# A change to a kernel

A Trainium2 kernel in raw Bass. Each change is traced through the code before it is run; then its result is given, and at the end why.

## The inputs

From the reference program:

~~~python
kernel_name = 'mk_decoder_postln_d2_seqx_r8_b80cb1'
~~~

The reference program's inputs, by name, type and shape:

~~~text
x: float32 [8, 128, 256]
ctx_2048: float32 [8, 128, 256]
L0_attn_qkv_w: float32 [768, 256]
L0_attn_qkv_b: float32 [768]
L0_attn_gate_w: float32 [256, 256]
L0_attn_gate_b: float32 [256]
L0_attn_proj_w: float32 [256, 256]
L0_attn_proj_b: float32 [256]
L0_attn_norm_w: float32 [256]
L0_xattn_ssm_kernel: float32 [16, 256]
L0_xattn_D: float32 [16]
L0_ffn_gate_weight: float32 [8, 256]
L0_ffn_gate_up_weights: float32 [8, 352, 256]
L0_ffn_down_weights: float32 [8, 256, 176]
L0_ffn_shared_gate_up: float32 [704, 256]
L0_ffn_shared_down: float32 [256, 352]
L1_attn_Wq: float32 [256, 2048]
L1_attn_bq: float32 [2048]
L1_attn_Wk: float32 [256, 128]
L1_attn_bk: float32 [128]
L1_attn_Wv: float32 [256, 128]
L1_attn_bv: float32 [128]
L1_attn_Wo: float32 [2048, 256]
L1_attn_bo: float32 [256]
L1_xattn_Wq: float32 [256, 256]
L1_xattn_Wk: float32 [256, 256]
L1_xattn_Wv: float32 [256, 256]
L1_ffn_Wr: float32 [256, 1]
L1_ffn_br: float32 [1]
L1_ffn_W1: float32 [256, 1024]
L1_ffn_b1: float32 [1024]
L1_ffn_W2: float32 [1024, 256]
L1_ffn_b2: float32 [256]
~~~

## The kernel

This version passes the check below. Parts that the changes do not touch are left out, as marked.

~~~python
from contextlib import ExitStack
import numpy as np
import concourse.bass as bass
from concourse import mybir
ALU = mybir.AluOpType
ACT = mybir.ActivationFunctionType
AX = mybir.AxisListType
F32 = mybir.dt.float32
BF16 = mybir.dt.bfloat16
U32 = mybir.dt.uint32
I32 = mybir.dt.int32
P = 128
B, T, C = 8, 128, 256
KC = C // P
PAIRS = B // 2
LN_EPS = 1e-5
RMS_EPS = 1e-6
QMAX = 127.0
TINY = 1e-5
ROUND = 12582912.0
H0, D0 = 16, 16
HS, DS = 16, 8
NE, FE = 8, 176
FSH = 352
NF = NE * FE + FSH
NFT = -(-NF // P)
H1, D1 = 16, 128
H2, D2 = 32, 8
DFF = 1024
NFF = DFF // P
TOPK = 16
PAD = 32
CONSTS = {"ident": 128, "ones": 128, "before": 128, "iota": 128, "causal": 128, "cos": 128,
          "sin": 128, "minus_half": 64, "rms_eps": 64, "ln_eps": 1,
          "euler": 8, "first_slot": 8}
CONST_AT = {}
# ... lines 37 to 40 left out
NCONST = _at
def build(nc, a):
    ctx = ExitStack()
    with ctx:
        def sb(name, shape, dt=F32):
            return ctx.enter_context(nc.sbuf_tensor(name, shape, dt))
        def sem(name):
            return ctx.enter_context(nc.semaphore(name))
        def rows(name, n):
            return a[name].rearrange("(o n) -> o n", o=1).broadcast_to([P, n])
        PS = ctx.enter_context(nc.psum_tensor("PS", [P, 8, 512], F32))
        def bank(p, k):
            return PS[:, 4 * p + k, :]
        X = sb("X", [P, B, C])
# ... lines 55 to 64 left out
        CT = sb("CT", [P, 2, KC, P])
# ... lines 66 to 74 left out
        Y = big[:, :].rearrange("p (l b n) -> p l b n", l=2, b=B)
        off = [0]
        def late(n):
            off[0] += n
            return big[:, off[0] - n:off[0]]
# ... lines 80 to 92 left out
        assert off[0] <= 16384
        Xc = sb("Xc", [P, 2, C])
        R = sb("R", [P, 2, C])
        XT = sb("XT", [P, 2, KC, P])
        WK = [sb(f"WK{i}", [P, 2, 2048]) for i in range(4)]
# ... lines 98 to 119 left out
        def cst(name, n=None):
            lo, hi = CONST_AT[name]
            return const[:, lo:hi if n is None else lo + n]
        ident = cst("ident")
        ones = cst("ones")
# ... lines 125 to 129 left out
        x_in = [sem(f"x_in{p}") for p in range(2)]
        x_free = [sem(f"x_free{p}") for p in range(2)]
        stats = sem("stats")
        normed = sem("normed")
        ctx_in = [sem(f"ctx_in{p}") for p in range(2)]
        toep_in = [sem(f"toep_in{p}") for p in range(2)]
        conv_w, conv_kv, conv_half, conv_mm, conv_out = (sem(n) for n in ("conv_w", "conv_kv", "conv_half", "conv_mm", "conv_out"))
        names = {
            "A": "xq xqT xqT_sb qkv deq qk_hi sub exp pv_lo pv_hi att ss rms xq2 xq2T xq2T_sb y",
            "B": "xT g o",
            "C": "xT xT_sb lg dl ex cw gu silu act aT aT_sb y",
            "D": "xT xT_sb kv kvb q qb rot half qkT qkT_sb s max exp rsum pn pT pT_sa pT_sv o o_sa o_sv y",
            "E": "xT xT_sb qkv sq pad qkT qkT_sb s exp oT oT_sb o",
            "F": "rest logit diag row rank keep ew esum w pick gath gath_sb up gelu down ol pickT pickT_sb back resid stats rstd out",
        }
        S = {f"{stage}_{n}": sem(f"{stage}_{n}") for stage, text in names.items() for n in text.split()}
        def nth(j, p, per=1, k=1, before=0):
            return j * (2 * per) + (p * per + k + before)
        def staggered(eng, turn):
            turn((0, 0), None)
            turn((0, 1), (0, 0))
            with eng.Fori(1, PAIRS) as j:
                turn((j, 0), (j - 1, 1))
                turn((j, 1), (j, 0))
            turn(None, (PAIRS - 1, 1))
        w = WK[0][:, :, :].rearrange("p a b -> p (a b)")
        F = {"diag": w[:, 0:1024].rearrange("p (b n) -> p b n", b=B),
# ... lines 157 to 170 left out
        HEADS_A_TURN = HS // PAIRS
        toep = WK[3][:, :, 1280:1536]
        def conv_kv_tile(c, l):
            return WK[0][:, c % 2, 1024 + l * 512:1536 + l * 512]
        def head(j, c, before=0):
            return j * HEADS_A_TURN + (c + 1 + before)
        def conv_products(eng, j, c, l):
            h = ctxT[:, :, l, :].rearrange("p b (h i) -> p b h i", i=DS)[:, :, j * HEADS_A_TURN + c, :]
            out = conv_kv_tile(c, l).rearrange("p (b i k) -> p b i k", b=B, i=DS)
            return eng.tensor_tensor(out, h.unsqueeze(3).broadcast_to([P, B, DS, DS]),
                                     h.unsqueeze(2).broadcast_to([P, B, DS, DS]), ALU.mult)
        def qk_products(eng, p, half):
            qkv = WK[0][:, p, 0:3 * C].rearrange("p (n h d) -> p n h d", n=3, h=H0)
            hs = slice(half * H0 // 2, (half + 1) * H0 // 2)
            return eng.tensor_tensor(WK[1 + half][:, p, :].rearrange("p (h g d) -> p h g d", h=H0 // 2, g=H0),
                                     qkv[:, 0, hs, :].unsqueeze(2).broadcast_to([P, H0 // 2, H0, D0]),
                                     qkv[:, 1, :, :].unsqueeze(1).broadcast_to([P, H0 // 2, H0, D0]), ALU.mult)
        def pv_products(eng, p, half):
            e = probs(p).rearrange("p (h g) -> p h g", h=H0)
            v = WK[0][:, p, 2 * C:3 * C].rearrange("p (g d) -> p d g", g=H0)
            hs = slice(half * H0 // 2, (half + 1) * H0 // 2)
            return eng.tensor_tensor(WK[1 + half][:, p, :].rearrange("p (h d g) -> p h d g", h=H0 // 2, d=D0),
                                     e[:, hs, :].unsqueeze(2).broadcast_to([P, H0 // 2, D0, H0]),
                                     v.unsqueeze(1).broadcast_to([P, H0 // 2, D0, H0]), ALU.mult)
        def probs(p):
            return WK[3][:, p, 0:H0 * H0]
        def PT3(p, i):
            return WK[2][:, p, i * 512:(i + 1) * 512]
        late2 = gu_w[:, :, :].rearrange("p k n -> p (k n)")
        def ET(p, i):
            return late2[:, (4 * p + i) * 512:(4 * p + i + 1) * 512]
        def OT(p):
            return late2[:, 4096 + p * 1024:4096 + (p + 1) * 1024]
        def VP(p):
            return WK[3][:, p, 0:H2 * PAD].rearrange("p (h d) -> p h d", d=PAD)
        block = ctx.enter_context(nc.Block())
        @block.sync
        def _(sp):
# ... lines 209 to 215 left out
            for p in range(2):
                sp.sem_inc(x_free[p], 1)
            for s in range(5):
                if s == 1:
# ... lines 220 to 234 left out
                with sp.Fori(PAIRS * s + 1, PAIRS * (s + 1) + 1) as n:
                    for p in range(2):
                        b = n * 2 + (p - 2 * PAIRS * s - 2)
                        if s:
                            sp.wait_ge(normed, n * 2 + (p - 2 * PAIRS * s - 2 + 1 + B * (s - 1) + 2))
                            src = X[:, b, :]
                        else:
                            src = a["x"][b, :, :]
                        sp.wait_ge(x_free[p], n)
                        sp.dma_start(Xc[:, p, :], src).then_inc(x_in[p], 16)
                        if s == 0 and p == 1:
                            for c in range(HEADS_A_TURN):
# ... lines 247 to 257 left out
        def _(pool):
            pool.sem_inc(normed, 2)
            def norm_tail(j, p, s):
                pool.wait_ge(stats, nth(j, p, before=B * s))
                pool.tensor_tensor(ve[:, p, :], mv[:, p, 1:2], cst("ln_eps"), ALU.add)
                pool.drain()
                pool.tensor_tensor(rstd[:, p, :], ve[:, p, :], cst("minus_half", 1), ALU.pow)
                pool.drain()
                pool.tensor_scalar(R[:, p, :], R[:, p, :], mv[:, p, 0:1], rstd[:, p, :], ALU.subtract, ALU.mult)
                pool.drain()
                pool.tensor_copy(X[:, j * 2 + p, :], R[:, p, :]).then_inc(normed, 1)
            pool.wait_ge(const_in, 48)
            def conv_heads(j, cs):
                for c in cs:
                    pool.wait_ge(conv_mm, head(j, c))
                    conv_products(pool, j, c, 0)
                    conv_products(pool, j, c, 1).then_inc(conv_kv, 1)
# ... lines 275 to 297 left out
            def rotate_half(j, p):
                q = WK[0][:, p, :].rearrange("p (h t d) -> p h t d", h=H1, t=2)
                o = WK[1][:, p, :].rearrange("p (h t d) -> p h t d", h=H1, t=2)
                sin = cst("sin").rearrange("p (t d) -> p t d", t=2)
                for i in range(4):
                    pool.wait_ge(S["D_qb"], nth(j, p, 4, i + 1))
                    hs = slice(4 * i, 4 * i + 4)
                    for t in range(2):
                        last = pool.tensor_tensor(o[:, hs, t, :], q[:, hs, 1 - t, :],
                                                  sin[:, t:t + 1, :].broadcast_to([P, 4, D1 // 2]), ALU.mult)
                    last.then_inc(S["D_half"], 1)
            def divide(j, p):
                e = WK[1][:, p, :].rearrange("p (h k) -> p h k", h=H1)
                for i in range(4):
                    hs = slice(4 * i, 4 * i + 4)
                    pool.wait_ge(S["D_rsum"], nth(j, p, 4, i + 1))
                    pool.tensor_tensor(e[:, hs, :], e[:, hs, :], rec[:, p, hs].unsqueeze(2).broadcast_to([P, 4, T]), ALU.mult)\
                        .then_inc(S["D_pn"], 1)
            def turn(new, old):
                if old:
                    divide(*old)
                if new:
                    rotate_half(*new)
                if old:
                    norm_tail(*old, 3)
# ... lines 323 to 331 left out
        def _(dve):
            def ln_stats(j, p, s):
                dve.drain()
                dve.bn_stats(st[:, p, :], R[:, p, :])
                dve.drain()
                dve.bn_aggr(mv[:, p, :], st[:, p, :]).then_inc(stats, 1)
            def r_free(j, p, s):
                dve.wait_ge(normed, nth(j, p, before=B * s))
            def quantise(j, p, src, scale, wcol):
                dve.tensor_reduce(sm[:, p, scale:scale + 1], src, AX.X, ALU.max, apply_absolute_value=True)
                dve.drain()
                dve.tensor_scalar(sm[:, p, scale:scale + 1], sm[:, p, scale:scale + 1], TINY, None, ALU.max)
                dve.drain()
                dve.reciprocal(sm[:, p, 3:4], sm[:, p, scale:scale + 1])
                dve.tensor_scalar(sm[:, p, scale + 1:scale + 2], sm[:, p, scale:scale + 1], wsc[:, wcol:wcol + 1],
                                  1.0 / QMAX, ALU.mult, ALU.mult)
                dve.drain()
                dve.tensor_scalar(XN_q[:, p, :], src, sm[:, p, 3:4], QMAX, ALU.mult, ALU.mult)
                dve.drain()
                return dve.tensor_scalar(xq[:, p, :], XN_q[:, p, :], ROUND, -ROUND, ALU.add, ALU.add)
# ... lines 352 to 362 left out
            def conv_taps(j, cs):
                for c in cs:
                    dve.wait_ge(toep_in[c % 2], j * 32 + (16 * (c // 2) + 16))
                    dve.scalar_tensor_tensor(toep[:, c % 2, 0:P], ident, d_skip[:, bass.ds(j * HEADS_A_TURN + c, 1)],
                                             toep[:, c % 2, 0:P], ALU.mult, ALU.add).then_inc(conv_w, 1)
            with dve.Fori(0, PAIRS) as j:
                for p in range(2):
                    dve.wait_ge(x_in[p], j * 16 + 16)
                    quantise(j, p, Xc[:, p, :], 0, 2).then_inc(S["A_xq"], 1)
                for p in range(2):
                    dve.wait_ge(S["A_qkv"], nth(j, p))
# ... lines 374 to 402 left out
                for p in range(2):
                    att = WK[3][:, p, 512:512 + C]
                    dve.wait_ge(S["A_att"], nth(j, p))
                    dve.tensor_tensor(att.rearrange("p (h d) -> p h d", d=D0),
                                      bank(p, 1)[:, 0:C].rearrange("p (h d) -> p h d", d=D0),
                                      rec[:, p, 0:H0].unsqueeze(2).broadcast_to([P, H0, D0]), ALU.mult)
                    dve.drain()
                    dve.tensor_tensor_reduce(XN_q[:, p, :], att, att, 1.0 / C, RMS_EPS, ALU.mult, ALU.add, sm[:, p, 4:5])\
                        .then_inc(S["A_ss"], 1)
                for p in range(2):
                    att = WK[3][:, p, 512:512 + C]
                    dve.wait_ge(S["A_rms"], nth(j, p))
                    dve.scalar_tensor_tensor(att, att, rms[:, p, 0:1], norm_w, ALU.mult, ALU.mult)
                    dve.drain()
                    quantise(j, p, att, 5, 3).then_inc(S["A_xq2"], 1)
                for p in range(2):
                    dve.wait_ge(S["A_y"], nth(j, p))
                    r_free(j, p, 0)
                    dve.scalar_tensor_tensor(R[:, p, :], bank(p, 2)[:, 0:C], sm[:, p, 6:7], proj_b, ALU.mult, ALU.add)
                    dve.drain()
                    dve.tensor_tensor(R[:, p, :], R[:, p, :], Xc[:, p, :], ALU.add).then_inc(x_free[p], 1)
                    ln_stats(j, p, 0)
            dve.wait_ge(conv_out, 2 + 2 * HS)
            with dve.Fori(0, PAIRS) as j:
# ... lines 427 to 434 left out
                for p in range(2):
                    dve.wait_ge(S["B_o"], nth(j, p))
                    r_free(j, p, 1)
                    dve.tensor_tensor(R[:, p, :], bank(p, 1)[:, 0:C], Xc[:, p, :], ALU.add).then_inc(x_free[p], 1)
                    ln_stats(j, p, 1)
            NU = NE + 1
            with dve.Fori(0, PAIRS) as j:
# ... lines 442 to 464 left out
                for p in range(2):
                    for e in range(NU):
                        dve.wait_ge(S["C_silu"], nth(j, p, NU, e + 1))
                        if e < NE:
                            i = dve.scalar_tensor_tensor(WK[1][:, p, e * FE:(e + 1) * FE], WK[0][:, p, e * FE:(e + 1) * FE],
                                                         cw[:, p, e:e + 1], bank(p, e % 4)[:, FE:2 * FE], ALU.mult, ALU.mult)
                        else:
                            i = dve.tensor_tensor(WK[1][:, p, NE * FE:NF], WK[0][:, p, NE * FE:NF],
                                                  bank(p, 1)[:, 0:FSH], ALU.mult)
                        i.then_inc(S["C_act"], 1)
                for p in range(2):
                    dve.wait_ge(S["C_y"], nth(j, p))
                    r_free(j, p, 2)
                    dve.tensor_tensor(R[:, p, :], bank(p, 0)[:, 0:C], Xc[:, p, :], ALU.add).then_inc(x_free[p], 1)
                    ln_stats(j, p, 2)
            dve.wait_ge(w3_in, 96)
            def bias(j, p):
# ... lines 482 to 493 left out
                dve.tensor_tensor(k[:, 0:D1], k[:, 0:D1], kt, ALU.add)
                r_free(j, p, 3)
                dve.tensor_tensor(R[:, p, :], Xc[:, p, :], bo, ALU.add).then_inc(x_free[p], 1)
                for i in range(4):
                    dve.wait_ge(S["D_q"], nth(j, p, 4, i + 1))
                    dve.tensor_tensor(q[:, i * 512:(i + 1) * 512], bank(p, (i + 1) % 4), bq[:, i * 512:(i + 1) * 512],
                                      ALU.add).then_inc(S["D_qb"], 1)
            def rotate(j, p, chunks):
                for i in chunks:
                    q = WK[0][:, p, i * 512:(i + 1) * 512]
                    dve.wait_ge(S["D_half"], nth(j, p, 4, i + 1))
                    dve.tensor_tensor(q.rearrange("p (h d) -> p h d", d=D1), q.rearrange("p (h d) -> p h d", d=D1),
                                      cst("cos").unsqueeze(1).broadcast_to([P, 4, D1]), ALU.mult)
                    dve.drain()
                    dve.tensor_tensor(q, q, WK[1][:, p, i * 512:(i + 1) * 512], ALU.add).then_inc(S["D_rot"], 1)
            def row_max(j, p):
                for i in range(4):
                    hs = slice(4 * i, 4 * i + 4)
                    dve.wait_ge(S["D_s"], nth(j, p, 4, i + 1))
                    dve.tensor_reduce(mx[:, p, hs], bank(p, (i + 1) % 4).rearrange("p (g t) -> p g t", g=4), AX.X, ALU.max)
                    dve.drain()
                    dve.tensor_scalar(nmx[:, p, hs], mx[:, p, hs], -(D1 ** -0.5), None, ALU.mult).then_inc(S["D_max"], 1)
            def one_over_sum(j, p):
                for i in range(4):
                    hs = slice(4 * i, 4 * i + 4)
                    dve.wait_ge(S["D_exp"], nth(j, p, 4, i + 1))
                    dve.reciprocal(rec[:, p, hs], msq[:, p, hs]).then_inc(S["D_rsum"], 1)
            def copy_pT(j, p):
                for i in range(2, 4):
                    dve.wait_ge(S["D_pT"], nth(j, p, 4, i + 1))
                    dve.tensor_copy(PT3(p, i), bank(p, (i + 1) % 4)).then_inc(S["D_pT_sv"], 1)
            def copy_o(j, p):
                for i in range(2, 4):
                    dve.wait_ge(S["D_o"], nth(j, p, 4, i + 1))
                    dve.tensor_copy(WK[0][:, p, i * 512:(i + 1) * 512], bank(p, (i + 1) % 4)).then_inc(S["D_o_sv"], 1)
            def residual(j, p):
                dve.wait_ge(S["D_y"], nth(j, p))
                dve.tensor_tensor(R[:, p, :], bank(p, 1)[:, 0:C], R[:, p, :], ALU.add)
                ln_stats(j, p, 3)
            def turn(new, old):
                if old:
                    row_max(*old)
                    one_over_sum(*old)
                if new:
                    bias(*new)
                if old:
                    copy_pT(*old)
                if new:
                    rotate(*new, (0, 1))
                if old:
                    copy_o(*old)
                if new:
                    rotate(*new, (2, 3))
                if old:
                    residual(*old)
            staggered(dve, turn)
            def inv_sqrt(x, y, t):
                dve.tensor_scalar(t.bitcast(I32), x.bitcast(I32), 1, None, ALU.logical_shift_right)
                dve.drain()
                dve.tensor_scalar(y.bitcast(I32), t.bitcast(I32), -1.0, float(0x5F3759DF), ALU.mult, ALU.add)
                for _ in range(4):
                    dve.drain()
                    dve.scalar_tensor_tensor(t, y, -0.5, y, ALU.mult, ALU.mult)
                    dve.drain()
                    dve.tensor_tensor(t, t, x, ALU.mult)
                    dve.drain()
                    dve.scalar_tensor_tensor(y, t, 1.5, y, ALU.add, ALU.mult)
                dve.drain()
            dve.memset(WK[0][:, :, :], 0.0)
            dve.memset(WK[3][:, :, 0:H2 * PAD], 0.0)
            dve.drain()
            for p in range(2):
                last = dve.memset(VP(p)[:, :, D2:D2 + 1], 1.0)
            last.then_inc(pads_clear, 1)
            def normalise_qk(j, p):
                dve.wait_ge(S["E_sq"], nth(j, p))
                dve.tensor_reduce(msq[:, p, :], WK[2][:, p, 0:512].rearrange("p (h d) -> p h d", d=D2), AX.X, ALU.add)
                dve.drain()
                dve.tensor_scalar(msq[:, p, :], msq[:, p, :], RMS_EPS, None, ALU.add)
                dve.drain()
                inv_sqrt(msq[:, p, :], rms[:, p, :], rec[:, p, :])
                dve.tensor_tensor(WK[0][:, p, :].rearrange("p (h d) -> p h d", d=PAD)[:, :, 0:D2],
                                  bank(p, 1).rearrange("p (h d) -> p h d", d=D2),
                                  rms[:, p, :].unsqueeze(2).broadcast_to([P, 2 * H2, D2]), ALU.mult)\
                    .then_inc(S["E_pad"], 1)
            def residual(j, p):
                dve.wait_ge(S["E_o"], nth(j, p))
                r_free(j, p, 4)
                o = PS[:, 4 * p + 2:4 * p + 4, :].rearrange("p k (h d) -> p (k h) d", d=PAD)
                dve.reciprocal(rec[:, p, 0:H2], o[:, :, D2])
                dve.drain()
                dve.tensor_tensor(R[:, p, :].rearrange("p (h d) -> p h d", d=D2), o[:, :, 0:D2],
                                  rec[:, p, 0:H2].unsqueeze(2).broadcast_to([P, H2, D2]), ALU.mult)
                dve.drain()
                dve.tensor_tensor(R[:, p, :], R[:, p, :], Xc[:, p, :], ALU.add).then_inc(x_free[p], 1)
                ln_stats(j, p, 4)
            def turn(new, old):
                if new:
                    normalise_qk(*new)
                if old:
                    residual(*old)
            staggered(dve, turn)
            dve.wait_ge(w5_in, 80)
            for b in range(B):
                dve.wait_ge(normed, 2 + 4 * B + b + 1)
                dve.tensor_tensor_reduce(F["junk"], X[:, b, :], wr, 1.0, 0.0, ALU.mult, ALU.add, F["logit"][:, b:b + 1])
                dve.drain()
            dve.tensor_scalar(F["logit"], F["logit"], br, None, ALU.add)
            dve.drain()
            for b in range(B):
                last = dve.tensor_scalar(F["diag"][:, b, :], ident, F["logit"][:, b:b + 1], None, ALU.mult)
            last.then_inc(S["F_diag"], 1)
            row = PS[:, 0:2, :].rearrange("p k (b t) -> p (k b) t", b=4)
            dve.wait_ge(S["F_row"], 1)
            dve.tensor_reduce(F["max"], row, AX.X, ALU.max)
            for b in range(B):
                dve.tensor_scalar(F["tmp"][:, b, :], row[:, b, :], F["logit"][:, b:b + 1], 0.0, ALU.is_gt, ALU.add,
                                  accum_out=F["above"][:, b:b + 1])
            dve.drain()
            for b in range(B):
                dve.scalar_tensor_tensor(F["tmp"][:, b, :], row[:, b, :], F["logit"][:, b:b + 1], cst("before"),
                                         ALU.is_equal, ALU.mult, accum_out=F["tied"][:, b:b + 1])
            dve.drain()
            dve.tensor_tensor(F["rank"], F["above"], F["tied"], ALU.add)
            dve.tensor_tensor(F["e"], F["logit"], F["max"], ALU.subtract).then_inc(S["F_rank"], 1)
            dve.drain()
            dve.tensor_scalar(F["keep"], F["rank"], float(TOPK), None, ALU.is_lt)
            dve.tensor_scalar(F["far"], F["rank"], float(TOPK), 1000.0, ALU.is_ge, ALU.mult)
            dve.tensor_tensor(F["slot"], F["rank"], cst("first_slot"), ALU.add)
            dve.drain()
            dve.tensor_tensor(F["slot"], F["slot"], F["far"], ALU.add)
            dve.drain()
            for b in range(B):
                last = dve.tensor_scalar(F["pick"][:, b, :], cst("iota"), F["slot"][:, b:b + 1], None, ALU.is_equal)
            last.then_inc(S["F_pick"], 1)
            dve.wait_ge(S["F_ew"], 1)
            dve.tensor_tensor(F["e"], F["e"], F["keep"], ALU.mult).then_inc(S["F_keep"], 1)
            dve.wait_ge(S["F_esum"], 1)
            dve.reciprocal(F["esum"], PS[:, 7, 0:B])
            dve.drain()
            dve.tensor_tensor(F["w"], F["e"], F["esum"], ALU.mult)
            dve.tensor_scalar(F["R"], X[:, :, :], 2.0, None, ALU.mult)
            dve.wait_ge(S["F_pickT"], 1)
            dve.tensor_copy(F["pickT"].rearrange("p b n -> p (b n)"), PS[:, 4:6, :].rearrange("p k n -> p (k n)"))\
                .then_inc(S["F_pickT_sb"], 1)
            dve.wait_ge(S["F_down"], 1)
            dve.tensor_tensor(F["ol"], PS[:, 6, 0:C], b2, ALU.add).then_inc(S["F_ol"], 1)
            for b in range(B):
                dve.wait_ge(S["F_back"], b + 1)
                dve.scalar_tensor_tensor(F["R"][:, b, :], PS[:, b % 4, 0:C], F["w"][:, b:b + 1],
                                         F["R"][:, b, :], ALU.mult, ALU.add)
                dve.drain()
                dve.bn_stats(F["st"][:, b, :], F["R"][:, b, :])
                dve.drain()
                dve.bn_aggr(F["mv"][:, b, :], F["st"][:, b, :]).then_inc(S["F_stats"], 1)
            dve.wait_ge(S["F_rstd"], 1)
            for b in range(B):
                dve.tensor_scalar(X[:, b, :], F["R"][:, b, :], F["mv"][:, b, 0:1], F["rstd"][:, b:b + 1],
                                  ALU.subtract, ALU.mult).then_inc(S["F_out"], 1)
        @block.scalar
        def _(act):
            def copy(dst, src):
                return act.activation(dst, src, ACT.Copy)
            act.sem_inc(conv_out, 2)
            def conv_copies(j, cs):
                for c in cs:
                    for l in range(2):
                        act.wait_ge(conv_half if l == 0 else conv_mm, head(j, c, before=2 * l))
                        copy(Y[:, l, :, :].rearrange("p b (h n) -> p b h n", h=HS)[:, :, j * HEADS_A_TURN + c, :],
                             bank(l, 3).rearrange("p (b n) -> p b n", b=B)).then_inc(conv_out, 1)
# ... lines 664 to 673 left out
                    act.activation(probs(p), probs(p), ACT.Exp, scale=D0 ** -0.5).then_inc(S["A_exp"], 1)
                conv_copies(j, (2, 3))
                for p in range(2):
                    act.wait_ge(S["A_xq2T"], nth(j, p))
                    copy(xqT[:, p, :, :].rearrange("p k t -> p (k t)"), bank(p, 1)[:, 0:P].bitcast(BF16)).then_inc(S["A_xq2T_sb"], 1)
            def xt_copy(j, p, stage):
                act.wait_ge(S[f"{stage}_xT"], nth(j, p))
                copy(XT[:, p, :, :].rearrange("p k t -> p (k t)"), bank(p, 0)[:, 0:C]).then_inc(S[f"{stage}_xT_sb"], 1)
            NU = NE + 1
            with act.Fori(0, PAIRS) as j:
                for p in range(2):
                    xt_copy(j, p, "C")
                for p in range(2):
                    for e in range(NU):
                        act.wait_ge(S["C_gu"], nth(j, p, NU, e + 1))
                        n = FE if e < NE else FSH
                        act.activation(WK[0][:, p, e * FE:e * FE + n], bank(p, e % 4)[:, 0:n], ACT.Silu).then_inc(S["C_silu"], 1)
                for p in range(2):
                    for i in range(4):
                        act.wait_ge(S["C_aT"], nth(j, p, 4, i + 1))
                        if i < 3:
                            last = copy(WK[2][:, p, i * 512:(i + 1) * 512], bank(p, i))
                        else:
                            copy(WK[2][:, p, 1536:1664], bank(p, 3)[:, 0:P])
                            last = copy(WK[2][0:NF - 13 * P, p, 1664:1792], bank(p, 3)[0:NF - 13 * P, P:2 * P])
                    last.then_inc(S["C_aT_sb"], 1)
            def copy_kT(j, p):
                act.wait_ge(S["D_qkT"], nth(j, p, 5, 1))
                copy(WK[3][:, p, 512:512 + P], bank(p, 0)[:, 0:P]).then_inc(S["D_qkT_sb"], 1)
            def copy_qT(j, p):
                for i in range(4):
                    act.wait_ge(S["D_qkT"], nth(j, p, 5, i + 2))
                    copy(WK[2][:, p, i * 512:(i + 1) * 512], bank(p, (i + 1) % 4)).then_inc(S["D_qkT_sb"], 1)
            def exponentials(j, p):
                for i in range(4):
                    act.wait_ge(S["D_max"], nth(j, p, 4, i + 1))
                    for n in range(4):
                        h = 4 * i + n
                        last = act.activation(WK[1][:, p, h * T:(h + 1) * T], bank(p, (i + 1) % 4)[:, n * T:(n + 1) * T],
                                              ACT.Exp, bias=nmx[:, p, h:h + 1], scale=D1 ** -0.5,
                                              accum_out=msq[:, p, h:h + 1])
                    last.then_inc(S["D_exp"], 1)
            def copy_pT(j, p):
                for i in range(2):
                    act.wait_ge(S["D_pT"], nth(j, p, 4, i + 1))
                    copy(PT3(p, i), bank(p, i + 1)).then_inc(S["D_pT_sa"], 1)
            def copy_o(j, p):
                for i in range(2):
                    act.wait_ge(S["D_o"], nth(j, p, 4, i + 1))
                    copy(WK[0][:, p, i * 512:(i + 1) * 512], bank(p, i + 1)).then_inc(S["D_o_sa"], 1)
            def turn(new, old):
                if new:
                    xt_copy(*new, "D")
                if old:
                    exponentials(*old)
                if old:
                    copy_pT(*old)
                if new:
                    copy_kT(*new)
                if old:
                    copy_o(*old)
                if new:
                    copy_qT(*new)
            staggered(act, turn)
            act.wait_ge(pads_clear, 1)
            def squares(j, p):
                act.wait_ge(S["E_qkv"], nth(j, p, before=2))
                act.activation(WK[2][:, p, 0:512], bank(p, 1), ACT.Square, scale=D2 ** -0.5)
                copy(VP(p)[:, :, 0:D2],
                     bank(p, 2)[:, 0:C].rearrange("p (h d) -> p h d", d=D2)).then_inc(S["E_sq"], 1)
            def copy_qkT(j, p):
                for i in range(4):
                    act.wait_ge(S["E_qkT"], nth(j, p, 4, i + 1))
                    last = copy(ET(p, i), bank(p, i))
                last.then_inc(S["E_qkT_sb"], 1)
            def exponentials(j, p):
                for n in range(8):
                    act.wait_ge(S["E_s"], nth(j, p, 8, n + 1))
                    act.activation(WK[1 + n // 4][:, p, (n % 4) * 512:(n % 4 + 1) * 512], bank(p, n % 4), ACT.Exp,
                                   scale=D2 ** -0.5).then_inc(S["E_exp"], 1)
            def copy_oT(j, p):
                for i in range(2):
                    act.wait_ge(S["E_oT"], nth(j, p, 2, i + 1))
                    copy(OT(p)[:, i * 512:(i + 1) * 512], bank(p, i)).then_inc(S["E_oT_sb"], 1)
            def turn(new, old):
                if new:
                    xt_copy(*new, "E")
                    squares(*new)
                if old:
                    exponentials(*old)
                if new:
                    copy_qkT(*new)
                if old:
                    copy_oT(*old)
            staggered(act, turn)
            act.wait_ge(S["F_rank"], 1)
            act.activation(F["e"], F["e"], ACT.Exp).then_inc(S["F_ew"], 1)
            act.wait_ge(S["F_gath"], 1)
            for k in range(KC):
                last = copy(F["gath"][:, k, :], PS[:, 2 + k, 0:P])
            last.then_inc(S["F_gath_sb"], 1)
            act.wait_ge(w5_in, 80)
            for f in range(NFF):
                act.wait_ge(S["F_up"], f + 1)
                act.activation(F["hid"][:, f, :], PS[:, f % 4, 0:P], ACT.Gelu,
                               bias=b1[:, f:f + 1]).then_inc(S["F_gelu"], 1)
        @block.tensor
        def _(pe):
            def turn_x(j, p, s, stage):
                pe.wait_ge(x_in[p], j * 16 + (s * 64 + 16))
                for k in range(KC):
                    last = pe.transpose(bank(p, 0)[:, k * P:(k + 1) * P], Xc[:, p, k * P:(k + 1) * P], ident)
                last.then_inc(S[f"{stage}_xT"], 1)
            pe.sem_inc(conv_mm, 2)
            pe.sem_inc(S["E_qkv"], 2)
            pe.wait_ge(const_in, 48)
            pe.wait_ge(bf_made, 1)
            pe.wait_ge(w_abs, 1)
            pe.matmul(bank(1, 3)[:, 0:2], ones, wsc[:, 0:2], start=True, stop=True).then_inc(w_abs_sum, 1)
            def conv_heads(j, cs):
                for c in cs:
                    near, far = toep[:, c % 2, 0:P], toep[:, c % 2, P:2 * P]
                    pe.wait_ge(conv_w, head(j, c))
                    pe.wait_ge(conv_kv, head(j, c))
                    pe.wait_ge(conv_out, j * (2 * HEADS_A_TURN) + (2 * c + 1))
                    pe.matmul(bank(0, 3), near, conv_kv_tile(c, 0), start=True, stop=True).then_inc(conv_half, 1)
                    pe.wait_ge(conv_out, j * (2 * HEADS_A_TURN) + (2 * c + 2))
                    pe.matmul(bank(1, 3), near, conv_kv_tile(c, 1), start=True, stop=False)
                    pe.matmul(bank(1, 3), far, conv_kv_tile(c, 0), start=False, stop=True).then_inc(conv_mm, 1)
            pe.wait_ge(w_signed, 1)
            with pe.Fori(0, PAIRS) as j:
                for p in range(2):
                    pe.wait_ge(S["A_xq"], nth(j, p))
                    for k in range(KC):
                        last = pe.transpose(bank(p, 0)[:, 0:P].bitcast(BF16)[:, k * P:(k + 1) * P], xq[:, p, k * P:(k + 1) * P], ident_bf[:, :])
                    last.then_inc(S["A_xqT"], 1)
                for p in range(2):
                    pe.wait_ge(S["A_xqT_sb"], nth(j, p))
                    for n, (lo, hi) in enumerate(((0, 512), (512, 768))):
                        for k in range(KC):
                            last = pe.matmul(bank(p, 1 + n)[:, 0:hi - lo], xqT[:, p, k, :], qkv_sign[:, k, lo:hi],
                                             start=(k == 0), stop=(k == KC - 1))
                    last.then_inc(S["A_qkv"], 1)
                conv_heads(j, range(HEADS_A_TURN))
                for p in range(2):
                    for half, made in enumerate((S["A_pv_lo"], S["A_pv_hi"])):
                        pe.wait_ge(made, nth(j, p))
                        for g in range(H0):
                            last = pe.matmul(bank(p, 1)[:, half * P:(half + 1) * P], ident,
                                             WK[1 + half][:, p, :].rearrange("p (n g) -> p g n", g=H0)[:, g, :],
                                             start=(g == 0), stop=(g == H0 - 1))
                    last.then_inc(S["A_att"], 1)
                for p in range(2):
                    pe.wait_ge(S["A_xq2"], nth(j, p))
                    for k in range(KC):
                        last = pe.transpose(bank(p, 1)[:, 0:P].bitcast(BF16)[:, k * P:(k + 1) * P], xq[:, p, k * P:(k + 1) * P], ident_bf[:, :])
                    last.then_inc(S["A_xq2T"], 1)
                for p in range(2):
                    pe.wait_ge(S["A_xq2T_sb"], nth(j, p))
                    for k in range(KC):
                        last = pe.matmul(bank(p, 2)[:, 0:C], xqT[:, p, k, :], proj_sign[:, k, :], start=(k == 0), stop=(k == KC - 1))
                    last.then_inc(S["A_y"], 1)
            with pe.Fori(0, PAIRS) as j:
                for p in range(2):
                    turn_x(j, p, 1, "B")
# ... lines 839 to 846 left out
            NU = NE + 1
# ... lines 848 to 887 left out
            def keys_values(j, p):
                pe.wait_ge(S["D_xT_sb"], nth(j, p))
                for k in range(KC):
                    last = pe.matmul(bank(p, 0)[:, 0:2 * D1], XT[:, p, k, :], wkv[:, k, :], start=(k == 0), stop=(k == KC - 1))
                last.then_inc(S["D_kv"], 1)
            def queries(j, p):
                pe.wait_ge(stats, nth(j - 1, p, before=3 * B))
                for i in range(4):
                    if i == 3:
                        pe.wait_ge(S["D_kvb"], nth(j, p))
                    for k in range(KC):
                        last = pe.matmul(bank(p, (i + 1) % 4), XT[:, p, k, :], wq[:, k, i * 512:(i + 1) * 512],
                                         start=(k == 0), stop=(k == KC - 1))
                    last.then_inc(S["D_q"], 1)
            def transpose_k(j, p):
                pe.wait_ge(S["D_qb"], nth(j, p, 4, 4))
                pe.transpose(bank(p, 0)[:, 0:P], WK[3][:, p, 0:D1], ident).then_inc(S["D_qkT"], 1)
            def transpose_q(j, p, chunks):
                for i in chunks:
                    pe.wait_ge(S["D_rot"], nth(j, p, 4, i + 1))
                    if i == 3:
                        pe.wait_ge(S["D_qkT_sb"], nth(j, p, 5, 1))
                    for n in range(4):
                        c = (4 * i + n) * D1
                        last = pe.transpose(bank(p, (i + 1) % 4)[:, n * T:(n + 1) * T], WK[0][:, p, c:c + D1], ident)
                    last.then_inc(S["D_qkT"], 1)
            def scores(j, p):
                for i in range(4):
                    b = (i + 1) % 4
                    pe.wait_ge(S["D_qkT_sb"], nth(j, p, 5, i + 2))
                    pe.matmul(bank(p, b), ident_bf[:, :], causal_bf[:, :].unsqueeze(1).broadcast_to([P, 4, P]), start=True, stop=True)
                    for n in range(4):
                        c = (4 * i + n) * T
                        last = pe.matmul(bank(p, b)[:, n * T:(n + 1) * T], WK[2][:, p, c:c + T], WK[3][:, p, 512:512 + P],
                                         start=False, stop=True, skip_group_check=True)
                    last.then_inc(S["D_s"], 1)
            def transpose_p(j, p):
                for i in range(4):
                    pe.wait_ge(S["D_pn"], nth(j, p, 4, i + 1))
                    for n in range(4):
                        c = (4 * i + n) * T
                        last = pe.transpose(bank(p, (i + 1) % 4)[:, n * T:(n + 1) * T], WK[1][:, p, c:c + T], ident)
                    last.then_inc(S["D_pT"], 1)
            def heads_out(j, p):
                for i in range(4):
                    pe.wait_ge(S["D_pT_sa" if i < 2 else "D_pT_sv"], nth(j, p, 2, i % 2 + 1))
                    pe.matmul(bank(p, (i + 1) % 4), WK[3][:, p, D1:2 * D1], PT3(p, i), start=True, stop=True).then_inc(S["D_o"], 1)
            def project(j, p):
                for i in range(4):
                    pe.wait_ge(S["D_o_sa" if i < 2 else "D_o_sv"], nth(j, p, 2, i % 2 + 1))
                    for h in range(4 * i, 4 * i + 4):
                        last = pe.matmul(bank(p, 1)[:, 0:C], WK[0][:, p, h * T:(h + 1) * T], wo[:, h, :],
                                         start=(h == 0), stop=(h == H1 - 1))
                last.then_inc(S["D_y"], 1)
            def turn(new, old):
                if new:
                    turn_x(*new, 3, "D")
                if old:
                    scores(*old)
                if new:
                    keys_values(*new)
                    queries(*new)
                if old:
                    transpose_p(*old)
                if new:
                    transpose_k(*new)
                if old:
                    heads_out(*old)
                if new:
                    transpose_q(*new, range(4))
                if old:
                    project(*old)
            staggered(pe, turn)
            pe.wait_ge(w4_in, 32)
            def keys_values(j, p):
                pe.wait_ge(ctx_in[p], j * 16 + 16)
                for k in range(KC):
                    pe.matmul(bank(p, 1)[:, C:2 * C], CT[:, p, k, :], xwkv[:, k, 0:C], start=(k == 0), stop=(k == KC - 1))
                for k in range(KC):
                    pe.matmul(bank(p, 2)[:, 0:C], CT[:, p, k, :], xwkv[:, k, C:2 * C], start=(k == 0), stop=(k == KC - 1))
            def queries(j, p):
                pe.wait_ge(S["E_xT_sb"], nth(j, p))
                for k in range(KC):
                    last = pe.matmul(bank(p, 1)[:, 0:C], XT[:, p, k, :], xwq[:, k, :], start=(k == 0), stop=(k == KC - 1))
                last.then_inc(S["E_qkv"], 1)
            def transpose_qk(j, p):
                pe.wait_ge(S["E_pad"], nth(j, p))
                for i in range(4):
                    for n in range(4):
                        c = (4 * i + n) * P
                        last = pe.transpose(bank(p, i)[:, n * P:(n + 1) * P], WK[0][:, p, c:c + P], ident)
                    last.then_inc(S["E_qkT"], 1)
            def scores(j, p, rd):
                for r in range(4):
                    if rd:
                        pe.wait_ge(S["E_exp"], nth(j, p, 8, r + 1))
                    at = slice(PAD * r, PAD * r + D2)
                    for g in range(4):
                        last = pe.matmul(bank(p, r)[:, g * P:(g + 1) * P], ET(p, 2 + rd)[at, g * P:(g + 1) * P],
                                         ET(p, rd)[at, g * P:(g + 1) * P], start=True, stop=True)
                    last.then_inc(S["E_s"], 1)
            def heads_out(j, p, i):
                for g in range(4):
                    for r in range(4):
                        h = 16 * i + 4 * g + r
                        last = pe.matmul(bank(p, i)[PAD * r:PAD * (r + 1), g * P:(g + 1) * P], VP(p)[:, h, :],
                                         WK[1 + i][:, p, (4 * r + g) * P:(4 * r + g + 1) * P], start=True, stop=True)
                last.then_inc(S["E_oT"], 1)
            def transpose_o(j, p):
                for i in range(2):
                    pe.wait_ge(S["E_oT_sb"], nth(j, p, 2, i + 1))
                    for g in range(4):
                        last = pe.transpose(bank(p, 2 + i)[:, g * P:(g + 1) * P], OT(p)[:, (4 * i + g) * P:(4 * i + g + 1) * P], ident)
                last.then_inc(S["E_o"], 1)
            def turn(new, old):
                if new:
                    turn_x(*new, 4, "E")
                if old:
                    pe.wait_ge(S["E_qkT_sb"], nth(*old))
                    scores(*old, 0)
                if new:
                    keys_values(*new)
                    queries(*new)
                if old:
                    scores(*old, 1)
                    pe.wait_ge(S["E_exp"], nth(*old, 8, 8))
                    heads_out(*old, 0)
                if new:
                    transpose_qk(*new)
                if old:
                    heads_out(*old, 1)
                    transpose_o(*old)
            staggered(pe, turn)
            pe.wait_ge(S["F_diag"], 1)
            for b in range(B):
                last = pe.matmul(PS[:, b // 4, (b % 4) * P:(b % 4 + 1) * P], ones, F["diag"][:, b, :], start=True, stop=True)
            last.then_inc(S["F_row"], 1)
            pe.wait_ge(S["F_pick"], 1)
            for k in range(KC):
                for b in range(B):
                    last = pe.matmul(PS[:, 2 + k, 0:P], X[:, b, k * P:(k + 1) * P], F["pick"][:, b, :], start=(b == 0), stop=(b == B - 1))
            last.then_inc(S["F_gath"], 1)
            for b in range(B):
                last = pe.transpose(PS[:, 4 + b // 4, (b % 4) * P:(b % 4 + 1) * P], F["pick"][:, b, :], ident)
            last.then_inc(S["F_pickT"], 1)
            pe.wait_ge(S["F_keep"], 1)
            pe.matmul(PS[:, 7, 0:B], ones, F["e"], start=True, stop=True).then_inc(S["F_esum"], 1)
            pe.wait_ge(S["F_gath_sb"], 1)
            pe.wait_ge(w5_in, 80)
            for f in range(NFF):
                if f >= 4:
                    pe.wait_ge(S["F_gelu"], f - 3)
                for k in range(KC):
                    last = pe.matmul(PS[:, f % 4, 0:P], w1[:, k, f * P:(f + 1) * P], F["gath"][:, k, :],
                                     start=(k == 0), stop=(k == KC - 1))
                last.then_inc(S["F_up"], 1)
            for f in range(NFF):
                pe.wait_ge(S["F_gelu"], f + 1)
                last = pe.matmul(PS[:, 6, 0:C], F["hid"][:, f, :], w2[:, f, :], start=(f == 0), stop=(f == NFF - 1))
            last.then_inc(S["F_down"], 1)
            pe.wait_ge(S["F_pickT_sb"], 1)
            pe.wait_ge(S["F_ol"], 1)
            for b in range(B):
                if b >= 4:
                    pe.wait_ge(S["F_stats"], b - 3)
                pe.matmul(PS[:, b % 4, 0:C], F["pickT"][:, b, :], F["ol"], start=True, stop=True)\
                    .then_inc(S["F_back"], 1)
def constants():
    c = np.zeros((P, NCONST), np.float32)
    def put(name, value):
        c[:, CONST_AT[name][0]:CONST_AT[name][1]] = value
    t = np.arange(P)
    put("ident", np.eye(P))
    put("ones", 1.0)
    put("before", t[None, :] < t[:, None])
    put("iota", t[None, :])
    put("causal", np.where(t[None, :] <= t[:, None], 0.0, -1e30))
    inv_freq = (1.0 / np.float32(10000.0) ** (np.arange(0, D1, 2, dtype=np.float32) / np.float32(D1))).astype(np.float32)
    ang = (t.astype(np.float32)[:, None] * inv_freq[None, :]).astype(np.float32)
    put("cos", np.tile(np.cos(ang), (1, 2)))
    put("sin", np.concatenate([-np.sin(ang), np.sin(ang)], axis=1))
    put("minus_half", -0.5)
    put("rms_eps", RMS_EPS)
    put("ln_eps", LN_EPS)
    put("euler", np.e)
    put("first_slot", TOPK * np.arange(B)[None, :])
    return c
def kernel(**inputs):
    import concourse.bacc as _bacc
    from concourse.bass_utils import run_bass_kernel_spmd as _run
    g = {k: np.asarray(v) for k, v in inputs.items()}
    def tiles(w):
        n = -(-w.shape[0] // P)
        if n * P != w.shape[0]:
            w = np.concatenate([w, np.zeros((n * P - w.shape[0], w.shape[1]), w.dtype)])
        return w.reshape(n, P, -1).transpose(1, 0, 2)
    halves = np.concatenate([np.arange(0, D1, 2), np.arange(1, D1, 2)])
    qcols = (np.arange(H1)[:, None] * D1 + halves[None, :]).ravel()
    xkv = np.concatenate([g["L1_xattn_Wk"], g["L1_xattn_Wv"]])
    taps = g["L0_xattn_ssm_kernel"]
    taps = np.concatenate([np.zeros((HS, P - 1), taps.dtype), taps], axis=1)
# ... lines 1089 to 1115 left out
    a = {k[3:]: nc.dram_tensor(k, v.shape, F32, kind="ExternalInput").ap() for k, v in arrays.items()}
    a["out"] = nc.dram_tensor("out_0", (B, T, C), F32, kind="ExternalOutput").ap()
# ... lines 1118 to 1121 left out
~~~

## The check

Each version is built for the chip and then run in the instruction-level simulator with its race detector on. The run must end, and the outputs must be finite and agree with the reference within bounds. A version can fail by a data race, a semaphore race, a deadlock, NaN or inf, wrong values, a read of memory that it has not written, or a refusal by the build. The simulator fills memory that was never written with NaN and refuses most reads of bytes that still belong to an earlier tile.

## Change 1, to the kernel above

~~~diff
--- before.py
+++ after.py
@@ -576,16 +576,18 @@
                                   bank(p, 1).rearrange("p (h d) -> p h d", d=D2),
                                   rms[:, p, :].unsqueeze(2).broadcast_to([P, 2 * H2, D2]), ALU.mult)\
                     .then_inc(S["E_pad"], 1)
+                r_free(j, p, 4)
+                dve.tensor_copy(R[:, p, :], Xc[:, p, :]).then_inc(x_free[p], 1)
             def residual(j, p):
                 dve.wait_ge(S["E_o"], nth(j, p))
-                r_free(j, p, 4)
                 o = PS[:, 4 * p + 2:4 * p + 4, :].rearrange("p k (h d) -> p (k h) d", d=PAD)
                 dve.reciprocal(rec[:, p, 0:H2], o[:, :, D2])
                 dve.drain()
-                dve.tensor_tensor(R[:, p, :].rearrange("p (h d) -> p h d", d=D2), o[:, :, 0:D2],
+                att = WK[3][:, p, H2 * PAD:H2 * PAD + C]
+                dve.tensor_tensor(att.rearrange("p (h d) -> p h d", d=D2), o[:, :, 0:D2],
                                   rec[:, p, 0:H2].unsqueeze(2).broadcast_to([P, H2, D2]), ALU.mult)
                 dve.drain()
-                dve.tensor_tensor(R[:, p, :], R[:, p, :], Xc[:, p, :], ALU.add).then_inc(x_free[p], 1)
+                dve.tensor_tensor(R[:, p, :], R[:, p, :], att, ALU.add)
                 ln_stats(j, p, 4)
             def turn(new, old):
                 if new:
@@ -746,8 +748,8 @@
                     act.wait_ge(S["E_qkT"], nth(j, p, 4, i + 1))
                     last = copy(ET(p, i), bank(p, i))
                 last.then_inc(S["E_qkT_sb"], 1)
-            def exponentials(j, p):
-                for n in range(8):
+            def exponentials(j, p, rd):
+                for n in range(4 * rd, 4 * rd + 4):
                     act.wait_ge(S["E_s"], nth(j, p, 8, n + 1))
                     act.activation(WK[1 + n // 4][:, p, (n % 4) * 512:(n % 4 + 1) * 512], bank(p, n % 4), ACT.Exp,
                                    scale=D2 ** -0.5).then_inc(S["E_exp"], 1)
@@ -758,9 +760,12 @@
             def turn(new, old):
                 if new:
                     xt_copy(*new, "E")
+                if old:
+                    exponentials(*old, 0)
+                if new:
                     squares(*new)
                 if old:
-                    exponentials(*old)
+                    exponentials(*old, 1)
                 if new:
                     copy_qkT(*new)
                 if old:
@@ -987,6 +992,7 @@
                                          ET(p, rd)[at, g * P:(g + 1) * P], start=True, stop=True)
                     last.then_inc(S["E_s"], 1)
             def heads_out(j, p, i):
+                pe.wait_ge(S["E_exp"], nth(j, p, 8, 8 if i else 5))
                 for g in range(4):
                     for r in range(4):
                         h = 16 * i + 4 * g + r
@@ -1010,7 +1016,6 @@
                     queries(*new)
                 if old:
                     scores(*old, 1)
-                    pe.wait_ge(S["E_exp"], nth(*old, 8, 8))
                     heads_out(*old, 0)
                 if new:
                     transpose_qk(*new)
~~~

### Trace

**Step 1. The hunks, in order.**
- DVE `normalise_qk`: adds `r_free(j, p, 4)`, then a copy `Xc[:, p, :]` → `R[:, p, :]` that increments `x_free[p]`.
- DVE `residual`: loses `r_free`. The quotient goes to `att = WK[3][:, p, 1024:1280]`, and the final add is `R + att` with no `x_free` increment.
- ACT `exponentials` takes `rd`, covering n = 0..3 or 4..7.
- ACT `turn`: half 0 now runs before `squares(new)`, half 1 after it.
- PE `heads_out` waits on `E_exp` itself: the 5th for i = 0, the 8th for i = 1. The wait for the 8th is removed from `turn`.

**Step 2. `r_free` moved earlier: can it block for ever?**
`nth(j, p, before=32)` is 2j + p + 33, and `normed` starts at 2.
- (0,0): waits for 33, that is 31 norms. Stage 3 gives 32 of them without any stage E work.
- (1,0): waits for 35, that is 33 norms, so norm (0,0) of stage E. That needs `stats` from `residual(0,0)`, which DVE issued one turn earlier.
- (3,1): waits for 40, that is 38 norms, so norm (2,1), which also comes from an earlier turn.

No cycle. The Pool lines for stage E are left out, but the count matches the printed `norm_tail`. The wait also means that the old R was read before the new copy overwrites it.

**Step 3. The new copy and its operands.**
The copy reads Xc after `dve.wait_ge(S["E_sq"], ...)`. That comes from ACT after `E_qkv`, which PE raises after `turn_x` waited on `x_in[p]`, so Xc has landed. PE's own reads of Xc are over by the same chain, so releasing Xc here is safe for Xc itself.

R is read next in `residual`, one turn later, with drains in between.

`att` ends at column 1280 of 2048, and VP stops at 1024, so the two do not overlap. The quotient writes all 256 columns before the add reads them, with `dve.drain()` between. Operands are SBUF fp32, with one PSUM tensor input at most in each instruction.

**Step 4. ACT halves against PE: is there a cycle?**
Middle turn, new = (1,0), old = (0,1).
- PE: `turn_x(new)`, `scores(old,0)`, `keys_values` and `queries(new)`, `scores(old,1)`, `heads_out(old,0)`, `transpose_qk(new)`, `heads_out(old,1)`, `transpose_o(old)`.
- ACT: `xt_copy(new)`, exponentials 0..3, `squares(new)`, exponentials 4..7, `copy_qkT(new)`, `copy_oT(old)`.

`queries` needs only `E_xT_sb`, which ACT gives first. Exponentials 0..3 need `scores(old,0)`, issued before. `squares` needs `E_qkv`. Exponentials 4..7 need `scores(old,1)`, which waits for exponentials 1 to 4. `transpose_qk` needs `E_pad`, so DVE after `squares`. All go forward. The first turn has no old and the last has no new; those orders are subsets.

**Step 5. Is the fifth exponential enough for `heads_out(old,0)`?**
It reads `WK[1]`, written by n = 0..3, and writes `bank(p, 0)`, last read by n = 4. ACT is strict FIFO and the count is cumulative, so `nth(j, p, 8, 5)` covers both. For i = 1, `bank(p, 1)` was read by n = 5 and `WK[2]` was filled by n = 4..7; the 8th covers them. `transpose_o` writes banks 2 and 3 after that, so n = 6 and 7 are done. Closed.

**Step 6. What else did the old `x_free` increment order?**
Before, it sat after the DVE reads of `o = PS[:, 4 * p + 2:4 * p + 4, :]`. The chain was: o read, R add, `x_free[p]`, SP's `sp.wait_ge(x_free[p], n)`, the load, `x_in[p]`, and `turn_x` of the next pair. So PE could not touch the banks of p until `residual` had read them. Now `x_free[p]` comes in `normalise_qk`, one turn before `residual`.

With p = 0:
- Turn new = (0,0): DVE `normalise_qk(0,0)` increments `x_free[0]`. SP may then load batch 2, whose `normed` threshold is a stage 3 value (2 + 1 + 24 + 2 = 29), so `x_in[0]` may rise early.
- Turn new = (0,1), old = (0,0): PE ends with `transpose_o(0,0)` into banks (0,2) and (0,3), raising `E_o`. DVE `residual(0,0)` waits for it, then runs `reciprocal`, a drain and the multiply, all on those banks.
- Turn new = (1,0), old = (0,1): PE goes on with `turn_x(1,0)`, `scores(0,1)` half 0, then `keys_values(1,0)`, which issues `pe.matmul(bank(p, 2)[:, 0:C], CT[:, p, k, :], ...)` into bank (0,2).

**Step 7. Does any other wait put that matmul after the DVE read?**
- `turn_x`: `x_in[0]`, no longer behind `residual(0,0)`.
- `E_qkT_sb` for (0,1): ACT, from `transpose_qk(0,1)`, behind `E_pad(0,1)`. DVE raises that in `normalise_qk(0,1)`, which its `turn` issues before `residual(0,0)`. Not a cover.
- `ctx_in[0]`: the SP lines for CT are left out. What is printed is that `E_qkv` is pre-incremented by 2, which suits a PE release of CT; no printed line brings in `residual`.
- ACT work before it (`copy_oT`, `xt_copy`) waits on PE only.
- `r_free(1,0)` in `normalise_qk(1,0)` is reached by DVE only after `E_sq(1,0)`, so after this matmul.

So nothing printed orders the PE write of bank (0,2) against the DVE reads of o in the same bank and quadrants. The Trainium skill's page on PSUM says that the hardware does not arbitrate a TensorE write against a VectorE access on one bank and quadrant: it raises a collision, with wrong data read. Bank (1,2) repeats this for p = 1, up to pair 3.

**Step 8. Other accesses of the same kind.**
`transpose_qk(new)` into banks 2 and 3 waits on `E_pad`, which DVE raises after the previous `residual` of that p; ordered. `turn_x` into bank (p,0) follows `E_oT_sb`; ordered. `queries` in bank (p,1) follows `copy_oT` in the same way.

**Step 9. Weighing.**
One fault stands: the early `x_free` removes the only printed ordering between `residual`'s reads of bank (p,2) and the next pair's `keys_values` write. The missing order is there on every schedule, from pair 1 on. Stale or mixed values in R would be a consequence and come later. The forecast is a data race on PSUM, with the unseen CT loading in SP as the remaining doubt.

Verdict before the run: it fails with a data race (chance of passing: 9 in 100).

### Result

The version failed with a data race.

~~~text
PsumBankConflict: PSUM bank conflict (core 0): PE WRITE(PS) and the earlier DVE READ(PS) both use PSUM bank 2, partitions 0-31, and nothing orders them: the earlier instruction is DVE instruction #816 and engine PE is only synchronized with DVE instructions through #813.
Prior Instruction I-1549 : DVE TensorTensor out=[dt.float32@WK3_set+1024:[[4096, 128], [1, 256]]] in=[dt.float32@PS_set+1024:[[4096, 128], [32, 32], [1, 8]], dt.float32@rec_set:[[128, 128], [1, 32], [0, 8]]] op=AluOpType.mult 
Current Instruction I-3631 :  PE Matmult out=[dt.float32@PS_set+1024:[[4096, 128], [1, 256]]] in=[dt.float32@big_set+12032:[[16384, 128], [1, 256]], dt.float32@CT_set:[[512, 128], [1, 128]]] start_tensor_calc=True stop_tensor_calc=False tile_size=(128, 128) tile_position=(0, 0) 
~~~

## Trying a fix

Steps 6 and 7 found this: DVE TensorTensor I-1549 (#816), the multiply in `residual`, reads PS+1024, bank 2; PE Matmult I-3631 in `keys_values` writes it, synchronized only through #813. PE needs the previous same-`p` `residual`, which `stats` signals, as stage D's `queries` already uses.

~~~diff
--- before.py
+++ after.py
@@ -967,4 +967,5 @@
             def keys_values(j, p):
                 pe.wait_ge(ctx_in[p], j * 16 + 16)
+                pe.wait_ge(stats, nth(j - 1, p, before=4 * B))
                 for k in range(KC):
                     pe.matmul(bank(p, 1)[:, C:2 * C], CT[:, p, k, :], xwkv[:, k, 0:C], start=(k == 0), stop=(k == KC - 1))
~~~

The threshold is 2j + p + 31. For (1,0) it is 33, raised by `residual(0,0)` after its reads of both banks; for pair 0 it is 31 or 32, stage D counts. That residual needs only `E_o` and work from earlier PE turns, so no cycle appears. `x_free` stays early. The remaining risk is a left-out line, perhaps a stage F load that relied on the late release. A pass is likely. Chance of passing: 88 in 100.

The patched version passed the check.

The run confirms that the added wait orders every conflict the check sees, with the early `x_free` kept; the patched version was not run on a chip. The patch cures the fault, giving up overlap of `keys_values` with `residual`. It also holds back the bank (p,1) matmuls, which need no such order. The forecast's "needs only `E_o`" is too narrow: DVE first passes `r_free`, which waits on Pool. Its stage F risk guessed at left-out lines.

## Why change 1 failed

The rule is that a TensorE write and a VectorE read on one bank and quadrant must be ordered. It comes from the message and from the Trainium skill's page on PSUM; by that page an overlap raises `PSUM_COLLISION` and the read mostly returns wrong data. Before the change, the `x_free` increment on the last add of `residual` came after both reads of `o`, so the next load and `turn_x` held PE back.

The trace in hindsight. Steps 6 and 7 decided it: the lost `x_free` chain, then the search for another wait. Both hold. The thresholds recount: 33, 35 and 40 in step 2, 29 in step 6. Step 2's "Stage 3 gives 32 of them" is wrong as worded: stages 0 to 3 give 32 norms together, eight each; its conclusion stands. Step 7 rested on left-out lines for `ctx_in` and guessed that the `E_qkv` pre-increment "suits a PE release of CT". The first result settles that doubt in effect: no wait before the matmul had brought PE past the read. The p = 1 repeat in step 7 is not in the message; the wait in the patched version covers it as well.

To carry over. When a buffer's release semaphore is moved earlier, list everything the old increment also ordered, here the PSUM reads before it on the same engine, and check that each next writer of those banks is still ordered after them, by a wait already there or by a new one.
